# A change to a kernel

A Trainium2 kernel in raw Bass for eight cores. Each change is traced through the code before it is run; then its result is given, and at the end why.

## The inputs

From the reference program:

~~~python
kernel_name = 'mk_sandwich_d1_jaxref_4096_87aedc'
def setup_inputs(seed: int = 0):
    np.random.seed(seed)
    _w = jnp.asarray
    def _L0_attn_setup():
        import jax, jax.numpy as jnp
        import numpy as np
        BLOCK_H = 32
        BLOCK_W = 32
        N_FEAT = 4096
        K_FEAT = 4096
        key = jax.random.key(seed)
        k1, k2, k3 = jax.random.split(key, 3)
        data = jax.random.normal(k1, (4, 1024, K_FEAT), dtype=jnp.float32)
        weight = jax.random.normal(k2, (N_FEAT, K_FEAT), dtype=jnp.float32) * 0.02
        nb, kb = (N_FEAT // BLOCK_H, K_FEAT // BLOCK_W)
        block_pattern = jax.random.randint(k3, (nb, kb), 0, 2, dtype=jnp.int32)
        mask = jnp.repeat(jnp.repeat(block_pattern, BLOCK_H, axis=0), BLOCK_W, axis=1)
        return {'data': data, 'weight': weight, 'mask': mask}
    _L0_attn_in = _L0_attn_setup()
    def _L0_ffn_setup():
        import jax, jax.numpy as jnp
        import numpy as np
        N_EXPERTS = 28
        TOP_K = 2
        RANK = 8
        LORA_ALPHA = 16
        SCALING = LORA_ALPHA / RANK
        TEMP = 1.0
        key = jax.random.key(seed)
        ks = jax.random.split(key, 5)
        B, S, D_IN, D_OUT = (4, 2048, 4096, 4096)
        x = jax.random.normal(ks[0], (B, S, D_IN), dtype=jnp.float32)
        base_W = jax.random.normal(ks[1], (D_OUT, D_IN), dtype=jnp.float32) * (1.0 / np.sqrt(D_IN))
        gate_W = jax.random.normal(ks[2], (N_EXPERTS, D_IN), dtype=jnp.float32) * (1.0 / np.sqrt(D_IN))
        lora_A = jax.random.normal(ks[3], (N_EXPERTS, RANK, D_IN), dtype=jnp.float32) * (1.0 / np.sqrt(D_IN))
        lora_B = jax.random.normal(ks[4], (N_EXPERTS, D_OUT, RANK), dtype=jnp.float32) * 0.01
        return {'x': x, 'base_W': base_W, 'gate_W': gate_W, 'lora_A': lora_A, 'lora_B': lora_B}
    _L0_ffn_in = _L0_ffn_setup()
    _d = {
        "L0_attn_data": _L0_attn_in["data"],
        "L0_attn_weight": _L0_attn_in["weight"],
        "L0_attn_mask": _L0_attn_in["mask"],
        "L0_ffn_base_W": _L0_ffn_in["base_W"],
        "L0_ffn_gate_W": _L0_ffn_in["gate_W"],
        "L0_ffn_lora_A": _L0_ffn_in["lora_A"],
        "L0_ffn_lora_B": _L0_ffn_in["lora_B"],
    }
    _x0 = _d["L0_attn_data"]
    _d["L0_attn_data"] = jax.random.normal(jax.random.fold_in(jax.random.key(seed), 1), (1, 16384, 4096), dtype=_x0.dtype)
    del _x0
    return _d
~~~

## The kernel

This version passes the check below. Parts that the changes do not touch are left out, as marked.

~~~python
import numpy as np
import ml_dtypes
import concourse.bass as bass
import concourse.mybir as mybir
from concourse.bass_utils import run_bass_kernel_spmd
F32 = mybir.dt.float32
BF16 = mybir.dt.bfloat16
I32 = mybir.dt.int32
AF = mybir.ActivationFunctionType
ALU = mybir.AluOpType
AX = mybir.AxisListType
NEG_BIG = -1e30
EPS = 1e-5
RSQRT_SEED = 1597463007.0
D = 4096
T = 2048
NT = 16
KC = 32
SW = 512
NW = 256
# ... lines 21 to 23 left out
AGW = ER + NE
SCALING = 2.0
SLOT = 16 * SW
G0 = list(range(0, 8))
# ... lines 28 to 33 stand in the diff
        self.nw = nw
        self.col = col
        self.pieces = pieces
        self.tiles = tiles
# ... lines 38 to 49 stand in the diff
    for w, tiles in [(w, G0) for w in range(7)] + [(7, ALL)] + [
# ... lines 51 to 61 left out
JA, AG_ITEM, JB = jobs()
LAST_ITEM = JB[-2].pieces[1][0]
# ... lines 64 to 76 stand in the diff
            ages = {w: max(i for i in range(item) if slot_of[i] == w) for w in range(3)}
# ... lines 78 to 80 left out
    for item, where in enumerate(slot_of):
        same = [i for i in range(item) if slot_of[i] == where]
        out.append((where, same[-1] if same else None, len(same)))
# ... lines 84 to 116 stand in the diff
                yield "th", None, [t]
# ... lines 118 to 121 left out
    for job in JB[:8]:
        for sub in job.subs[:2]:
# ... lines 124 to 131 left out
    for sub in JB[7].subs[2:]:
        yield "tg", None, sub
        yield "b", JB[7], sub
    for job in JB[8:-2]:
        for sub in job.subs:
            yield "b", job, sub
    for job in JB[-2:]:
# ... lines 139 to 141 left out
        for job in JB[-2:]:
            yield "b", job, [t]
def narrow(job):
    return job.nw == NW
def direct(job):
    return job in JB[-2:]
class Count:
    def __init__(self):
        self.unit_free = []
# ... lines 151 to 155 left out
        self.rows_done = {}
# ... lines 157 to 163 stand in the diff
                self.rows_done[kind, tiles[0]] = ev
# ... lines 165 to 174 left out
            else:
                for t in tiles:
                    ev += 1
# ... lines 178 to 185 stand in the diff
                    self.mm_of[kind, job.n0, t] = m
                if tiles[-1] == job.tiles[-1]:
                    if len(job.pieces) == 2:
                        first += 1
                        self.item_free[job.pieces[0][0]] = ("ra", first)
# ... lines 191 to 201 stand in the diff
    ag = agf.reshape(KC, 128, AGW).transpose(1, 0, 2)
    lbf = np.zeros((256, D), dtype=f)
    lbf[:ER] = loraB.transpose(0, 2, 1).reshape(ER, D)
# ... lines 205 to 212 stand in the diff
                lb=c(lb, dtype=f).reshape(8, 128, 2 * SW),
                id=idm)
def build(nc, io):
    x_ap, xp_ap, y_ap = io["x"], io["xp"], io["y"]
    wtn, wtw, mk, bw = io["wtn"], io["wtw"], io["mk"], io["bw"]
    ag, lb, id_ap = io["ag"], io["lb"], io["id"]
    stg = {"a": nc.dram_tensor("stga", [NT, 128, D], BF16).ap(),
           "b": nc.dram_tensor("stgb", [NT, 128, D], BF16).ap()}
# ... lines 221 to 223 left out
    sb = lambda name, shape, dt: st_.enter_context(nc.sbuf_tensor(name, shape, dt))
    sem = lambda name: st_.enter_context(nc.semaphore(name))
# ... lines 226 to 255 stand in the diff
        return sst[:, off[name] + i:off[name] + i + n]
    def G(name, i=0, n=1):
        return gx[:, goff[name] + i:goff[name] + i + n]
    def slot(t):
        return xT[:, t * D:(t + 1) * D]
    def lhsT(t, k):
        return xT[:, t * D + k * 128:t * D + (k + 1) * 128]
    def slot3(t):
        return slot(t).rearrange("p (k z) -> p k z", k=KC, z=128)
    def wslot(item, n=SLOT):
        where = PLACE[item][0]
        if where == LAST_SLOT:
            return xT[:, 6 * D:8 * D]
# ... lines 269 to 287 stand in the diff
        b = n % NXR
        return misc[:, b * 2048:(b + 1) * 2048].bitcast(F32)
# ... lines 290 to 295 stand in the diff
    def lbt(j):
# ... lines 297 to 309 left out
    OUT = out_buffers()
    def fo(n):
# ... lines 312 to 321 stand in the diff
    s_x1w = pair("s_x1w"); c_tg = sem("c_tg")
    s_z = [sem(f"s_z{i}") for i in range(3)]
    s_fx = [sem(f"s_fx{i}") for i in range(3)]
    s_out = [sem(f"s_out{i}") for i in range(4)]
# ... lines 326 to 336 stand in the diff
            eng.wait_ge(free_sem[what], n)
# ... lines 338 to 342 left out
    NPIECE = 64
    with nc.Block() as block:
        @block.gpsimd
# ... lines 346 to 356 stand in the diff
                    g.wait_ge(c_mm, CNT.mm_of["b", JB[7].n0, G0[-1]])
                elif before is not None:
                    what, n = CNT.item_free[before]
                    g.wait_ge(free_sem[what], n)
# ... lines 361 to 371 stand in the diff
                    g.wait_ge(c_mm, CNT.jobs_out["b", before.n0,
                                                 before.tiles[-1]])
                else:
                    g.wait_ge(c_mr, NPIECE)
                g.dma_start(lbt(j), lb[JB[j].n0 // SW]).then_inc(s_lb[j % 2], 16)
            def b_piece(j, h):
                item = JB[j].pieces[h][0]
                weights(item, wslot(item), bw[JB[j].n0 // SW][h])
            def b_job(j):
# ... lines 381 to 416 stand in the diff
                a_piece(JA[j], 1)
# ... lines 418 to 431 left out
            b_piece(n - 1, 1)
# ... lines 433 to 449 stand in the diff
            def load_xr(t, c):
                n = t * 4 + c
# ... lines 452 to 457 stand in the diff
                                         c * 1024:(c + 1) * 1024]
# ... lines 459 to 502 left out
        def _(pe):
# ... lines 504 to 506 left out
            def bank(n):
                return ps[n % BANKS]
            def piece_ready(kind, item):
# ... lines 510 to 512 left out
                if kind == "a":
                    pe.wait_ge(c_wm, item + 1)
                else:
                    where, _, uses = PLACE[item]
                    pe.wait_ge(s_w[where], 16 * (uses + 1))
            def token_ready(kind, t):
# ... lines 519 to 525 stand in the diff
                for i, t in enumerate(tiles):
                    z8 = (t % 8) * 256
                    for c in range(2):
                        z = (c * 4 + i) * 128
                        ins = pe.transpose(
                            bank(n)[:].bitcast(BF16)[:, z:z + 128],
# ... lines 532 to 565 stand in the diff
                elif kind == "h":
# ... lines 567 to 575 left out
                    ins.then_inc(c_hs, 1)
                    u += 1
                else:
# ... lines 579 to 581 left out
                    for h, (item, k0, k1) in enumerate(job.pieces):
# ... lines 583 to 588 left out
                        for i, t in enumerate(tiles):
# ... lines 590 to 599 left out
                            if last and low:
                                wait_use(pe, s_lb, j)
                                if ("g", t) not in seen:
                                    seen.add(("g", t))
                                    pe.wait_ge(c_ev, CNT.rows_done["tg", t])
# ... lines 605 to 610 left out
                            if last:
                                ins.then_inc(c_mm, 1)
# ... lines 613 to 633 stand in the diff
                sc.wait_ge(c_ev, CNT.sub_done["b", t])
                for q in range(2):
                    n = 2 * t + q
                    b, uses = OUT[n]
                    if uses:
                        sc.wait_ge(s_out[b], 16 * uses)
# ... lines 640 to 648 stand in the diff
                if kind == "tg":
                    tg += 1
                    sc.wait_ge(c_tg, tg)
                    z = (tiles[0] % 8) * 128
                    sc.activation(
# ... lines 654 to 656 left out
                            "p (k z) -> p k z", k=2, z=512),
# ... lines 658 to 667 stand in the diff
                        sc.activation(slot(t)[:, q * 1024:(q + 1) * 1024],
                                      ps[u % BANKS][:].bitcast(BF16), AF.Copy
# ... lines 670 to 678 stand in the diff
                        sc.wait_ge(c_d, t // 4 + 1)
                        sc.activation(G("e", 0, 4), G("d", 0, 4), AF.Exp
                                      ).then_inc(c_e, 1)
                    u += 1
# ... lines 683 to 689 stand in the diff
                        if direct(job):
# ... lines 691 to 699 stand in the diff
                        sc.activation(p, p, AF.Square,
                                      accum_out=qcol[:, col:col + 1]
                                      ).then_inc(c_ev, 1)
                        ev += 1
                        u += 1
                        if direct(job):
# ... lines 706 to 708 left out
                                final(t - 1)
# ... lines 710 to 729 stand in the diff
            def vf(ins):
                ins.then_inc(c_v, 1)
                nv["n"] += 1
            def vw():
                v.wait_ge(c_v, nv["n"])
            def rsqrt(out, n):
                vw()
                vf(v.tensor_scalar(S("hv", 0, n), S("v1", 0, n), -0.5, None,
                                   ALU.mult))
                vf(v.tensor_scalar(out.bitcast(I32), S("v1", 0, n).bitcast(I32),
                                   -0.5, RSQRT_SEED, ALU.mult, ALU.add))
                for _ in range(3):
                    vw()
                    vf(v.tensor_tensor(S("t4", 0, n), out, out, ALU.mult))
                    vw()
                    vf(v.tensor_tensor(S("t4", 0, n), S("t4", 0, n),
                                       S("hv", 0, n), ALU.mult))
                    vw()
                    vf(v.scalar_tensor_tensor(out, S("t4", 0, n), 1.5, out,
# ... lines 749 to 758 stand in the diff
                                    AX.X, ALU.add).then_inc(c_mr, 1)
                v.wait_ge(c_mr, q0 + n)
                vf(v.tensor_scalar(bm[:, 2 * q0:2 * (q0 + n)],
                                   msum[:, 2 * q0:2 * (q0 + n)], 0.0, None,
                                   ALU.is_gt))
            def masked(job, h):
                item, k0, k1 = job.pieces[h]
                w3 = wslot(item).rearrange("p (k n) -> p k n", k=k1 - k0,
                                           n=job.nw)
# ... lines 768 to 775 stand in the diff
                        c = job.n0 // 32 + b
                        ins = v.tensor_scalar(w3[:, p0:p1, b * 32:(b + 1) * 32],
# ... lines 778 to 793 stand in the diff
                def cols(a):
                    return a[:, t0 * NCA:(t0 + n) * NCA].rearrange(
                        "p (t c) -> p t c", t=n, c=NCA)[:, :, 0:nc_]
                vf(v.tensor_reduce(S("asum", 0, n), cols(acol), AX.X, ALU.add))
                vf(v.tensor_reduce(S("qsum", 0, n), cols(qcol), AX.X, ALU.add))
                vw()
                vf(v.tensor_scalar(S("mu", 0, n), S("asum", 0, n), 1.0 / D,
                                   None, ALU.mult))
                vw()
                vf(v.tensor_tensor(S("t4", 0, n), S("mu", 0, n),
                                   S("mu", 0, n), ALU.mult))
                vw()
                vf(v.scalar_tensor_tensor(S("v1", 0, n), S("qsum", 0, n),
                                          1.0 / D, S("t4", 0, n), ALU.mult,
# ... lines 808 to 816 stand in the diff
                                              S("t4", 0, n), ALU.max, ALU.add))
                else:
                    vf(v.tensor_scalar(S("v1", 0, n), S("v1", 0, n), 0.0, EPS,
                                       ALU.max, ALU.add))
                rsqrt(S(rname, t0, n), n)
                vw()
                vf(v.scalar_tensor_tensor(S(mname, t0, n), S("mu", 0, n), -1.0,
                                          S(rname, t0, n), ALU.mult, ALU.mult))
                vw()
                return n
            def between(t):
# ... lines 828 to 831 left out
                for c in range(4):
# ... lines 833 to 838 left out
                    v.scalar_tensor_tensor(yc, yc, S("rA", t), xr(n), ALU.mult,
                                           ALU.add).then_inc(c_x1, 1)
# ... lines 841 to 847 left out
                vf(v.tensor_scalar(S("v1"), S("mv", 2 * (t % 2) + 1), EPS, None,
                                   ALU.add))
                rsqrt(S("r1", t % 2), 1)
                vw()
            def rows(t):
                wait_use(v, s_x1w, t)
# ... lines 854 to 868 stand in the diff
                    lg = S("lg", i * NE, NE)
                    v.wait_ge(c_hs, t + 1)
# ... lines 871 to 950 left out
            def last(t):
                v.wait_ge(s_fx[t % 3], 16 * (t // 3 + 1))
                for q in range(2):
                    n = 2 * t + q
                    v.wait_ge(c_fa, n - 15)
                    v.tensor_tensor(fo(n), fo(n),
                                    fx(t)[:, 2048 * q:2048 * (q + 1)],
# ... lines 958 to 1012 stand in the diff
# ... lines 1013 to 1029 left out
def kernel(L0_attn_data, L0_attn_weight, L0_attn_mask, L0_ffn_base_W,
           L0_ffn_gate_W, L0_ffn_lora_A, L0_ffn_lora_B):
    n_cores = 8
# ... lines 1033 to 1039 stand in the diff
        np.asarray(L0_ffn_base_W, dtype=np.float32),
        np.asarray(L0_ffn_gate_W, dtype=np.float32),
        np.asarray(L0_ffn_lora_A, dtype=np.float32),
        np.asarray(L0_ffn_lora_B, dtype=np.float32))
# ... lines 1044 to 1046 left out
    io["x"] = nc.dram_tensor("x", [T, D], F32, kind="ExternalInput").ap()
    io["xp"] = nc.dram_tensor("xp", [T, D], F32, kind="ExternalInput").ap()
    io["y"] = nc.dram_tensor("y", [T, D], F32, kind="ExternalOutput").ap()
    for nm, dt_ in (("wtn", F32), ("wtw", F32), ("mk", I32), ("bw", F32),
                    ("ag", F32), ("lb", F32), ("id", BF16)):
        io[nm] = nc.dram_tensor(nm, list(host[nm].shape), dt_,
# ... lines 1053 to 1063 left out
~~~

## The check

Each version is built for the chip and then run in the instruction-level simulator with its race detector on. The run must end, and the outputs must be finite and agree with the reference within bounds. A version can fail by a data race, a semaphore race, a deadlock, NaN or inf, wrong values, a read of memory that it has not written, or a refusal by the build. The simulator fills memory that was never written with NaN and refuses most reads of bytes that still belong to an earlier tile.

## Change 1, to the kernel above

~~~diff
--- before.py
+++ after.py
@@ -28,6 +28,7 @@
 G1 = list(range(8, 16))
 ALL = G0 + G1
 BANKS = 8
+NARROW = 4
 class Job:
     def __init__(self, n0, nw, col, pieces, tiles, sub=4):
         self.n0 = n0
@@ -38,12 +39,12 @@
         self.subs = [tiles[i:i + sub] for i in range(0, len(tiles), sub)]
 def jobs():
     a, b, n = [], [], 0
-    for j in range(2):
+    for j in range(NARROW):
         a.append(Job(j * NW, NW, j, [(n, 0, 32)], ALL))
         n += 1
-    for w, tiles in ((1, ALL), (2, ALL), (3, ALL), (4, G0), (5, G0), (6, G0),
+    for w, tiles in ((2, ALL), (3, ALL), (4, G0), (5, G0), (6, G0),
                      (7, ALL), (6, G1), (5, G1), (4, G1)):
-        a.append(Job(w * SW, SW, w + 1, [(n, 0, 16), (n + 1, 16, 32)], tiles))
+        a.append(Job(w * SW, SW, w + 2, [(n, 0, 16), (n + 1, 16, 32)], tiles))
         n += 2
     ag = [n]
     n += 1
@@ -64,13 +65,11 @@
 MISC_SLOT = 3
 LAST_SLOT = 4
 def places():
-    last_misc = JA[7].pieces[1][0]
+    last_misc = JA[8].pieces[1][0]
     slot_of = []
     for item in range(LAST_ITEM):
-        if item < 2:
-            slot_of.append(item)
-        elif item < last_misc:
-            slot_of.append([MISC_SLOT, 2, 0, 1][(item - 2) % 4])
+        if item < last_misc:
+            slot_of.append([0, 1, 2, MISC_SLOT][item % 4])
         elif item == last_misc:
             slot_of.append(MISC_SLOT)
         else:
@@ -84,33 +83,32 @@
     return out, last_misc
 PLACE, LAST_MISC = places()
 PACE = {2: (7, 11), 3: (7, 15), 4: (6, 11), 5: (6, 15), 6: (5, 11), 7: (5, 15)}
-NCA = 9
+NCA = 10
 NCB = 8
-WARM_TO = 5
-WARM = 16
-SHARED = 7
-AHEAD = 8
-BACKLOG = {7: [0, 1, 2, 3], 9: [4, 5, 6, 7], 11: [8, 9], 13: [10, 11],
-           15: [12, 13, 14, 15]}
+FIRST = """s0 0.0 s1 s2 1.0 s3 2.0 3.0 0.1 1.1 2.1 s4 3.1 s5 4.0 s6 4.1 s7 5.0
+5.1 6.0 6.1 7.0 7.1 0.2 1.2 2.2 s8 3.2 4.2 s9 5.2 s10 6.2 7.2 s11 8.0 8.1 s12
+9.0 9.1 s13 10.0 10.1 s14 11.0 11.1 s15 12.0 8.2 13.0 9.2 14.0 10.2 15.0 12.1
+13.1 14.1 15.1 11.2 12.2 13.2 14.2 15.2""".split()
 BEHIND = ({2: [0], 3: [1], 4: [2], 5: [3, 4], 6: [5], 7: [6, 7]},
           {3: [8], 4: [9], 5: [10], 6: [11, 12], 7: [13], 8: [14], 9: [15]})
 def steps():
-    done = 1
-    yield "tp", None, [0]
-    for t in range(NT):
-        while done < NT and done <= t + (1 if t < 4 else 2):
-            yield "tp", None, [done]
-            done += 1
-        yield "a", JA[0], [t]
-        for e in BACKLOG.get(t, []):
-            yield "a", JA[1], [e]
-    for job in JA[2:8]:
-        for sub in job.subs:
+    for word in FIRST:
+        if word[0] == "s":
+            yield "sm", None, [int(word[1:])]
+        else:
+            t, c = word.split(".")
+            yield "a", JA[int(c)], [int(t)]
+    for sub in JA[3].subs:
+        yield "a", JA[3], sub
+    for job in JA[4:9]:
+        for i, sub in enumerate(job.subs):
             yield "a", job, sub
-    for sub in JA[8].subs[:2]:
-        yield "a", JA[8], sub
+            if job in JA[4:6] and i % 2:
+                yield "vs", None, [4 * (2 * JA.index(job) - 8 + i // 2)]
+    for sub in JA[9].subs[:2]:
+        yield "a", JA[9], sub
     n = 0
-    for job in JA[8:]:
+    for job in JA[9:]:
         for sub in job.subs[-2:]:
             yield "a", job, sub
             for t in BEHIND[0].get(n, []):
@@ -157,7 +155,11 @@
         self.mm_of = {}
         ev = hu = m = first = st = 0
         for kind, job, tiles in steps():
-            if kind in ("tp", "th"):
+            if kind == "sm":
+                self.unit_free.append(("r0", tiles[0] + 1))
+            elif kind == "vs":
+                self.unit_free.append(("v0", tiles[0] // 4 + 1))
+            elif kind == "th":
                 for _ in range(4):
                     ev += 1
                     self.unit_free.append(("ev", ev))
@@ -178,8 +180,7 @@
                     m += 1
                     self.unit_free.append(("ev", ev))
                     self.out_of[kind, job.n0, t] = ev
-                    if not narrow(job) or m % 2:
-                        st += 1
+                    st += 1
                     if not direct(job):
                         self.store_of[kind, t] = st - 1
                     self.sub_done[kind, t] = ev
@@ -191,11 +192,22 @@
                     self.item_free[job.pieces[-1][0]] = ("mm", m)
                     self.jobs_out[kind, job.n0, tiles[-1]] = m
 CNT = Count()
+def units_of(what):
+    out, n = {}, 0
+    for kind, job, tiles in steps():
+        if kind == what:
+            out[tiles[0]] = n
+        n += (4 if kind == "th" else
+              1 if kind in ("tg", "sm", "vs") else len(tiles))
+    return out
+SUM_UNIT = units_of("sm")
+VAR_UNIT = units_of("vs")
 def host_layouts(W, mask, baseW, gateW, loraA, loraB):
     f = np.float32
     wp = W.reshape(8, SW, 128, 32).transpose(0, 2, 3, 1)
-    wtn = np.stack([wp[0][:, :, j * NW:(j + 1) * NW] for j in range(2)])
-    wtw = wp[1:].reshape(7, 128, 2, 16, SW).transpose(0, 2, 1, 3, 4)
+    wtn = np.stack([wp[j // 2][:, :, j % 2 * NW:(j % 2 + 1) * NW]
+                    for j in range(NARROW)])
+    wtw = wp[2:].reshape(6, 128, 2, 16, SW).transpose(0, 2, 1, 3, 4)
     mk = mask.reshape(8, 16, 32, 128, 32).transpose(0, 3, 1, 2, 4)
     bw = baseW.reshape(8, SW, 2, 16, 128).transpose(0, 2, 4, 3, 1)
     agf = np.concatenate([loraA.reshape(ER, D).T, gateW.T], axis=1)
@@ -205,8 +217,8 @@
     lb = lbf.reshape(2, 128, 8, SW).transpose(2, 1, 0, 3)
     idm = np.asarray(np.eye(128).astype(ml_dtypes.bfloat16))
     c = np.ascontiguousarray
-    return dict(wtn=c(wtn, dtype=f).reshape(2, 128, 32 * NW),
-                wtw=c(wtw, dtype=f).reshape(7, 2, 128, 16 * SW),
+    return dict(wtn=c(wtn, dtype=f).reshape(NARROW, 128, 32 * NW),
+                wtw=c(wtw, dtype=f).reshape(6, 2, 128, 16 * SW),
                 mk=c(mk, dtype=np.int32).reshape(8, 128, 16 * 1024),
                 bw=c(bw, dtype=f).reshape(8, 2, 128, 16 * SW),
                 ag=c(ag, dtype=f).reshape(128, KC * AGW),
@@ -226,30 +238,33 @@
     pair = lambda n: [sem(n + "0"), sem(n + "1")]
     xT = sb("xT", [128, NT * D], BF16)
     ring = sb("ring", [128, 3 * SLOT], BF16)
-    misc = sb("misc", [128, 12288], BF16)
+    misc = sb("misc", [128, 16384], BF16)
     evs = sb("evs", [128, 2 * 1024], BF16)
-    reg = sb("reg", [128, 4096], BF16)
+    reg = misc[:, 12288:16384]
+    ones = sb("ones", [128, 128], BF16)
+    sqp = sb("sqp", [128, 4 * 128], F32)
+    sqt = sb("sqt", [128, 128], F32)
     ident = sb("ident", [128, 128], BF16)
     acol = sb("acol", [128, NT * NCA], F32)
     qcol = sb("qcol", [128, NT * NCA], F32)
     bm = sb("bm", [128, 128], F32)
     msum = sb("msum", [128, 128], F32)
     bst = sb("bst", [128, 48], F32)
-    sst = sb("sst", [128, 600], F32)
+    sst = sb("sst", [128, 560], F32)
     ps = [st_.enter_context(nc.psum_tensor(f"ps{i}", [128, 512], F32))
           for i in range(BANKS)]
     off = {}
     cur = 0
-    for name, n in (("mv", 4), ("v1", 4), ("hv", 4), ("t4", 4), ("mv0", 2 * NT),
-                    ("nm0", NT), ("asum", 4), ("qsum", 4), ("mu", 4),
+    for name, n in (("mv", 4), ("v1", 4), ("hv", 4), ("t4", 4), ("v0", NT),
+                    ("one", 1), ("asum", 4), ("qsum", 4), ("mu", 4),
                     ("rA", NT), ("mrA", NT), ("r1", 2), ("fr", 1), ("rB", NT),
                     ("mrB", NT), ("lg", 4 * NE), ("m8", 32), ("i1", 8),
                     ("i2", 8), ("z1", NE), ("z2", NE), ("k1", 4 * NE),
                     ("k2", 4 * NE)):
         off[name] = cur
         cur += n
-    assert cur <= 600
-    gx = sb("gx", [128, 64], F32)
+    assert cur <= 560
+    gx = sb("gx", [128, 36], F32)
     goff = {"d": 0, "e": 4, "o": 8, "p1": 12, "p2": 16, "t": 20, "c1": 24,
             "c2": 28, "t3": 32}
     def S(name, i=0, n=1):
@@ -269,19 +284,16 @@
         if where == MISC_SLOT:
             return misc[:, 0:n]
         return ring[:, where * SLOT:where * SLOT + n]
-    XSET = [0, 1, 2] * 4 + [0, 1, 0, 1]
+    XSET = [0, 1, 2, 3, 0, 1, 2, 3, 0, 1, 2, 4, 0, 2, 4, 0]
     def xprev(t):
         same = [e for e in range(t) if XSET[e] == XSET[t]]
         return same[-1] if same else None
     def xuse(t):
         return sum(XSET[e] == XSET[t] for e in range(t))
-    LAST_IN_MISC = max(t for t in range(NT) if XSET[t] == 0)
-    LAST_IN_RING = max(t for t in range(NT) if XSET[t] == 1)
-    assert LAST_IN_MISC == 14 and LAST_IN_RING == 15
     def xf(t):
-        return (misc[:, 0:8192], ring[:, 2 * SLOT:3 * SLOT], xT[:, 12 * D:14 * D])[XSET[t]].bitcast(F32)
-    def xn(t):
-        return (misc[:, 8192:12288], slot(15), slot(14))[XSET[t]]
+        return (misc[:, 0:8192], xT[:, 12 * D:14 * D], xT[:, 14 * D:16 * D],
+                ring[:, 2 * SLOT:3 * SLOT], misc[:, 8192:16384])[XSET[t]].bitcast(F32)
+    sqb = misc[:, 8192:12288].bitcast(F32)
     NXR = 5
     hfb = misc[:, 10240:12288]
     def xr(n):
@@ -290,6 +302,8 @@
     def mpiece(q):
         if q < 8:
             return xT[:, 8 * D + q * 2048:8 * D + (q + 1) * 2048]
+        if q < 16:
+            return misc[:, 8192 + (q % 4) * 2048:8192 + (q % 4 + 1) * 2048]
         return reg[:, (q % 2) * 2048:(q % 2 + 1) * 2048]
     def hbt(g):
         return reg[:, 0:2048] if g == 0 else misc[:, 0:2048]
@@ -312,10 +326,11 @@
         b = OUT[n][0]
         z = misc[:, 2048 + 4096 * b:2048 + 4096 * (b + 1)] if b < 2 else slot(n // 2)
         return z.bitcast(F32)
-    s_w = [sem(f"s_w{i}") for i in range(5)]; s_wa = sem("s_wa")
+    s_w = [sem(f"s_w{i}") for i in range(5)]
+    s_na = [sem(f"s_na{i}") for i in range(NARROW)]
     s_m = pair("s_m"); s_lb = pair("s_lb")
-    s_x = [sem(f"s_x{i}") for i in range(3)]
-    s_me = [sem(f"s_me{i}") for i in range(8)]
+    s_x = [sem(f"s_x{i}") for i in range(5)]
+    s_me = [sem(f"s_me{i}") for i in range(16)]
     s_st = [sem(f"s_st{i}") for i in range(4)]; s_id = sem("s_id")
     s_y = [sem(f"s_y{i}") for i in range(2)]
     s_xr = [sem(f"s_xr{i}") for i in range(NXR)]
@@ -326,11 +341,13 @@
     c_fr = sem("c_fr"); c_fa = sem("c_fa")
     c_tp = sem("c_tp"); c_mm = sem("c_mm"); c_hs = sem("c_hs")
     c_ra = sem("c_ra"); c_ev = sem("c_ev"); c_hu = sem("c_hu")
-    c_xn = sem("c_xn"); c_xq = sem("c_xq"); c_r0 = sem("c_r0"); c_mr = sem("c_mr")
+    c_xc = sem("c_xc"); c_sm = sem("c_sm"); c_r0 = sem("c_r0"); c_mr = sem("c_mr")
+    c_on = sem("c_on"); c_sq = sem("c_sq"); c_sr = sem("c_sr"); c_vs = sem("c_vs")
+    c_v0 = sem("c_v0"); c_sa = sem("c_sa")
     c_wm = sem("c_wm"); c_v = sem("c_v"); c_x1 = sem("c_x1")
     c_h = sem("c_h"); c_d = sem("c_d")
     c_e = sem("c_e"); c_y = sem("c_y")
-    free_sem = {"ev": c_ev, "hu": c_hu, "hs": c_hs, "ra": c_ra, "mm": c_mm}
+    free_sem = {"r0": c_r0, "v0": c_v0, "ev": c_ev, "hu": c_hu, "hs": c_hs, "ra": c_ra, "mm": c_mm}
     def wait_bank(eng, u):
         if u >= BANKS:
             what, n = CNT.unit_free[u - BANKS]
@@ -346,11 +363,32 @@
         def _(g):
             def mask_of(q0, n):
                 for q in range(q0, q0 + n):
-                    if q >= 10:
-                        g.wait_ge(c_mr, q - 1)
+                    if q == 12:
+                        g.wait_ge(c_r0, max(t for t in range(NT) if XSET[t] == 4) + 1)
+                    if q >= 16:
+                        g.wait_ge(c_mr, max(q - 1, 16))
                     g.dma_start(mpiece(q), mk[q // 8][:, (q % 8) * 2048:
                                                       (q % 8 + 1) * 2048]
-                                ).then_inc(s_me[q] if q < 8 else s_m[q % 2], 16)
+                                ).then_inc(s_me[q] if q < 16 else s_m[q % 2], 16)
+            def token_rows(t):
+                if xprev(t) is not None:
+                    g.wait_ge(c_r0, xprev(t) + 1)
+                elif XSET[t] == 4:
+                    g.wait_ge(c_mr, 12)
+                g.dma_start(xf(t), xp_ap[t * 128:(t + 1) * 128, :]
+                            ).then_inc(s_x[XSET[t]], 16)
+            def columns(c):
+                item = JA[c].pieces[0][0]
+                where, _, uses = PLACE[item]
+                w = wslot(item)
+                if c == 2:
+                    g.wait_ge(c_r0, max(t for t in range(NT) if XSET[t] == 3) + 1)
+                if c == 3:
+                    g.wait_ge(c_r0, max(t for t in range(NT) if XSET[t] == 0) + 1)
+                g.dma_start(w[:, 0:SLOT // 2], wtn[c][:, 0:SLOT // 2]
+                            ).then_inc(s_na[c], 16)
+                g.dma_start(w[:, SLOT // 2:SLOT], wtn[c][:, SLOT // 2:SLOT]
+                            ).then_inc(s_w[where], 16)
             def weights(item, dst, src):
                 where, before, _ = PLACE[item]
                 if item == LAST_ITEM:
@@ -361,11 +399,7 @@
                 g.dma_start(dst, src).then_inc(s_w[where], 16)
             def a_piece(job, h):
                 item = job.pieces[h][0]
-                if job.nw == NW:
-                    src = wtn[job.n0 // NW]
-                else:
-                    src = wtw[job.n0 // SW - 1][h]
-                weights(item, wslot(item), src)
+                weights(item, wslot(item), wtw[job.n0 // SW - 2][h])
             def low_rank(j):
                 if j >= 2:
                     before = JB[j - 2]
@@ -381,36 +415,28 @@
                 low_rank(j)
                 b_piece(j, 0)
                 b_piece(j, 1)
-            def normalised(t):
-                g.wait_ge(c_r0, t + 1)
-                g.wait_ge(c_tp, 4 * (xprev(t) + 1))
-                g.tensor_scalar(xn(t)[:, 2048:4096], xf(t)[:, 2048:4096],
-                                S("nm0", t), None, ALU.add).then_inc(c_xq, 1)
+            token_rows(0)
             mask_of(0, 4)
-            g.dma_start(ring[:, 0:SLOT // 2], wtn[0][:, 0:SLOT // 2]).then_inc(s_wa, 16)
-            g.dma_start(ring[:, SLOT // 2:SLOT], wtn[0][:, SLOT // 2:SLOT]
-                        ).then_inc(s_w[0], 16)
-            for t in range(NT):
-                if t == 3:
-                    mask_of(4, 4)
-                    a_piece(JA[1], 0)
-                if t >= SHARED:
-                    normalised(t)
-                if t == 4:
-                    mask_of(8, 2)
-                if t in (8, 10, 12):
-                    mask_of(t + 2, 2)
-                if t == LAST_IN_MISC:
-                    g.wait_ge(c_xn, LAST_IN_MISC + 1)
-                    g.wait_ge(c_xq, LAST_IN_MISC + 1 - SHARED)
-                    a_piece(JA[2], 0)
-            g.wait_ge(c_xn, LAST_IN_RING + 1)
-            g.wait_ge(c_xq, LAST_IN_RING + 1 - SHARED)
-            a_piece(JA[2], 1)
+            columns(0)
+            for t in range(1, 4):
+                token_rows(t)
+            mask_of(4, 4)
+            columns(1)
+            for t in range(4, 8):
+                token_rows(t)
+            mask_of(8, 4)
+            columns(2)
+            for t in range(8, NT):
+                token_rows(t)
+            mask_of(12, 4)
+            columns(3)
             mask_of(16, 8)
-            a_piece(JA[3], 0)
-            made = 24
-            for j in range(3, len(JA)):
+            a_piece(JA[4], 0)
+            a_piece(JA[4], 1)
+            mask_of(24, 8)
+            a_piece(JA[5], 0)
+            made = 32
+            for j in range(5, len(JA)):
                 if made < NPIECE:
                     mask_of(made, 8)
                     made += 8
@@ -433,17 +459,6 @@
         @block.sync
         def _(sy):
             sy.dma_start(ident[:], id_ap).then_inc(s_id, 16)
-            for t in range(NT):
-                if xprev(t) is not None:
-                    sy.wait_ge(c_xn, xprev(t) + 1)
-                    if xprev(t) >= SHARED:
-                        sy.wait_ge(c_xq, xprev(t) + 1 - SHARED)
-                if t == 1:
-                    sy.wait_ge(s_me[2], 16)
-                if t == 2:
-                    sy.wait_ge(s_w[0], 16)
-                sy.dma_start(xf(t), xp_ap[t * 128:(t + 1) * 128, :]
-                             ).then_inc(s_x[XSET[t]], 16)
             def load_y(t):
                 wait_store(sy, CNT.store_of["a", t])
                 sy.dma_start(slot(t), stg["a"][t]).then_inc(s_y[t % 2], 16)
@@ -452,6 +467,8 @@
                 if n == 0:
                     what, m = CNT.item_free[LAST_MISC]
                     sy.wait_ge(free_sem[what], m)
+                if n == 4:
+                    sy.wait_ge(c_sr, 2 * NT)
                 if n >= NXR:
                     sy.wait_ge(c_x1, n - NXR + 1)
                 sy.dma_start(xr(n), x_ap[t * 128:(t + 1) * 128,
@@ -519,7 +536,10 @@
                 if (kind, t) in seen:
                     return
                 seen.add((kind, t))
-                pe.wait_ge(c_ev, CNT.rows_done["tp" if kind == "a" else "th", t])
+                if kind == "a":
+                    pe.wait_ge(c_r0, t + 1)
+                else:
+                    pe.wait_ge(c_ev, CNT.rows_done["th", t])
             def turn_gated(n, tiles):
                 pe.wait_ge(c_hu, tiles[-1] + 1)
                 wait_bank(pe, n)
@@ -532,34 +552,42 @@
                             hfb[:, z8 + c * 128:z8 + (c + 1) * 128],
                             ident[:])
                 ins.then_inc(c_tg, 1)
-            def warm(n):
-                wait_bank(pe, n)
-                for k in range(WARM):
-                    pe.matmul(bank(n)[:], lhsT(0, k), slot(0)[:, 0:512],
-                              start=True, stop=True)
             gated = None
             for kind, job, tiles in steps():
                 if kind == "tg":
                     gated = (u, tiles)
                     u += 1
-                elif kind in ("tp", "th"):
+                elif kind == "sm":
                     t = tiles[0]
-                    if kind == "tp":
-                        if t == 0:
-                            pe.wait_ge(s_id, 16)
-                        pe.wait_ge(c_xn, t + 1)
-                        rows = xn(t)
-                    else:
-                        pe.wait_ge(c_h, t + 1)
-                        rows = slot(t)
+                    if t == 0:
+                        pe.wait_ge(c_on, 2)
+                    pe.wait_ge(c_xc, t + 1)
+                    wait_bank(pe, u)
+                    for k in range(KC):
+                        ins = pe.matmul(bank(u)[:, 0:128], ones[:], lhsT(t, k),
+                                        start=(k == 0), stop=(k == KC - 1))
+                    ins.then_inc(c_sm, 1)
+                    u += 1
+                elif kind == "vs":
+                    pe.wait_ge(c_sa, tiles[0] + 4)
+                    wait_bank(pe, u)
+                    for i in range(4):
+                        ins = pe.matmul(bank(u)[:, i:i + 1],
+                                        sqp[:, i * 128:(i + 1) * 128], S("one"),
+                                        start=True, stop=True)
+                    ins.then_inc(c_vs, 1)
+                    u += 1
+                elif kind == "th":
+                    t = tiles[0]
+                    if t == 0:
+                        pe.wait_ge(s_id, 16)
+                    pe.wait_ge(c_h, t + 1)
                     for q in range(4):
                         wait_bank(pe, u)
-                        if kind == "tp" and q == 2 and t >= SHARED:
-                            pe.wait_ge(c_xq, t + 1 - SHARED)
                         for k in range(8):
                             ins = pe.transpose(
                                 bank(u)[:].bitcast(BF16)[:, k * 128:(k + 1) * 128],
-                                rows[:, (8 * q + k) * 128:(8 * q + k + 1) * 128],
+                                slot(t)[:, (8 * q + k) * 128:(8 * q + k + 1) * 128],
                                 ident[:])
                         ins.then_inc(c_tp, 1)
                         u += 1
@@ -613,21 +641,30 @@
                             elif tiles[-1] == job.tiles[-1] and t == tiles[-1]:
                                 ins.then_inc(c_ra, 1)
                     u += len(tiles)
-                    if job is JA[0] and tiles[0] <= WARM_TO:
-                        warm(u)
         @block.scalar
         def _(sc):
             u = 0
             tp = 0
             m = 0
             ev = 0
-            def normalised(t):
-                sc.wait_ge(c_r0, t + 1)
-                if xprev(t) is not None:
-                    sc.wait_ge(c_tp, 4 * (xprev(t) + 1))
-                n = 2048 if t >= SHARED else D
-                sc.activation(xn(t)[:, 0:n], xf(t)[:, 0:n], AF.Identity,
-                              bias=S("nm0", t)).then_inc(c_xn, 1)
+            def rounded(t):
+                sc.wait_ge(s_x[XSET[t]], 16 * (xuse(t) + 1))
+                if t == 8:
+                    sc.wait_ge(c_mr, 8)
+                if t == 12:
+                    sc.wait_ge(c_r0, max(e for e in range(NT) if XSET[e] == 1) + 1)
+                if t == 14:
+                    sc.wait_ge(c_r0, max(e for e in range(NT) if XSET[e] == 2) + 1)
+                sc.activation(slot(t), xf(t), AF.Copy).then_inc(c_xc, 1)
+            def squares(n):
+                t, h = n // 2, n % 2
+                sc.wait_ge(c_r0, NT)
+                if n == 0:
+                    sc.wait_ge(c_mr, 16)
+                else:
+                    sc.wait_ge(c_sr, n)
+                sc.activation(sqb, slot(t)[:, 2048 * h:2048 * (h + 1)], AF.Square
+                              ).then_inc(c_sq, 1)
             def final(t):
                 sc.wait_ge(c_fr, t - 7)
                 sc.wait_ge(s_z[t % 3], 16 * (t // 3 + 1))
@@ -640,9 +677,7 @@
                     sc.activation(fo(n), fz(t)[:, 2048 * q:2048 * (q + 1)],
                                   AF.Identity, bias=S("mrB", t),
                                   scale=S("rB", t)).then_inc(c_fa, 1)
-            def ahead(t):
-                return min(t + 1 if t < AHEAD else t + 2, NT - 1)
-            normalised(0)
+            rounded(0)
             tg = 0
             d = 0
             for kind, job, tiles in steps():
@@ -658,10 +693,14 @@
                         AF.Copy).then_inc(c_ev, 1)
                     ev += 1
                     u += 1
-                elif kind in ("tp", "th"):
+                elif kind == "sm":
+                    if tiles[0] + 1 < NT:
+                        rounded(tiles[0] + 1)
+                    u += 1
+                elif kind == "vs":
+                    u += 1
+                elif kind == "th":
                     t = tiles[0]
-                    if kind == "tp" and 8 <= t < 12:
-                        sc.wait_ge(c_mr, 2 * (t - 7))
                     for q in range(4):
                         tp += 1
                         sc.wait_ge(c_tp, tp)
@@ -670,9 +709,6 @@
                                       ).then_inc(c_ev, 1)
                         ev += 1
                         u += 1
-                    if kind == "tp":
-                        for e in range(ahead(t - 1) + 1, ahead(t) + 1):
-                            normalised(e)
                 elif kind == "h":
                     t = tiles[0]
                     if t % 4 == 3:
@@ -683,7 +719,6 @@
                 else:
                     for t in tiles:
                         col = t * NCA + job.col
-                        half = m % 2 if narrow(job) else 0
                         m += 1
                         sc.wait_ge(c_mm, m)
                         p = ps[u % BANKS][:, 0:job.nw]
@@ -691,9 +726,9 @@
                             sc.wait_ge(c_y, 2 * (t - 2))
                             out = fz(t)[:, job.n0:job.n0 + job.nw]
                         else:
-                            if half == 0 and d >= 4:
+                            if d >= 4:
                                 sc.wait_ge(s_st[d % 4], 16 * (d // 4))
-                            e0 = (d % 4) * SW + half * NW
+                            e0 = (d % 4) * SW
                             out = evs[:, e0:e0 + job.nw]
                         sc.activation(out, p, AF.Copy,
                                       accum_out=acol[:, col:col + 1])
@@ -710,20 +745,15 @@
                             if job is JB[-1] and t == G1[-1]:
                                 final(t)
                             continue
-                        if narrow(job) and half == 0:
-                            first = t
-                            continue
-                        if narrow(job):
-                            src = evs[:, e0 - NW:e0 + NW].rearrange(
-                                "p (a n) -> p a n", a=2, n=NW)
-                            dst = stg[kind][first:t + 1, :,
-                                            job.n0:job.n0 + NW].transpose([1, 0, 2])
-                        else:
-                            src = evs[:, e0:e0 + SW]
-                            dst = stg[kind][t][:, job.n0:job.n0 + SW]
+                        src = evs[:, e0:e0 + job.nw]
+                        dst = stg[kind][t][:, job.n0:job.n0 + job.nw]
                         sc.wait_ge(c_ev, ev)
                         sc.dma_start(dst, src).then_inc(s_st[d % 4], 16)
                         d += 1
+                        if job in JA[4:6] and (t // 4) % 2 == 0:
+                            e = 16 * (JA.index(job) - 4) + 8 * (t // 8) + 2 * (t % 4)
+                            squares(e)
+                            squares(e + 1)
         @block.vector
         def _(v):
             nv = {"n": 0}
@@ -749,10 +779,10 @@
                                               ALU.add, ALU.mult))
             def mask_of(q0, n):
                 for q in range(q0, q0 + n):
-                    if q < 8:
+                    if q < 16:
                         v.wait_ge(s_me[q], 16)
                     else:
-                        v.wait_ge(s_m[q % 2], 16 * (q // 2 - 3))
+                        v.wait_ge(s_m[q % 2], 16 * (q // 2 - 7))
                     v.tensor_reduce(msum[:, 2 * q:2 * q + 2],
                                     mpiece(q).rearrange("p (b z) -> p b z",
                                                         b=2, z=1024),
@@ -768,8 +798,8 @@
                 where, _, uses = PLACE[item]
                 vw()
                 parts = [(0, k1 - k0, s_w[where], 16 * (uses + 1))]
-                if item == 0:
-                    parts = [(0, 16, s_wa, 16), (16, 32, s_w[0], 16)]
+                if narrow(job):
+                    parts = [(0, 16, s_na[item], 16), (16, 32, s_w[where], 16)]
                 for p0, p1, signal, value in parts:
                     v.wait_ge(signal, value)
                     for b in range(job.nw // 32):
@@ -778,16 +808,31 @@
                                               w3[:, p0:p1, b * 32:(b + 1) * 32],
                                               bm[:, c:c + 1], None, ALU.mult)
                 ins.then_inc(c_wm, 1)
-            def token_stats(t):
-                v.wait_ge(s_x[XSET[t]], 16 * (xuse(t) + 1))
-                for c in range(8):
-                    vf(v.bn_stats(bst[:, 6 * c:6 * c + 6],
-                                  xf(t)[:, 512 * c:512 * (c + 1)]))
-                vw()
-                vf(v.bn_aggr(S("mv0", 2 * t, 2), bst[:]))
-                vw()
-                v.tensor_scalar(S("nm0", t), S("mv0", 2 * t), -1.0, None,
-                                ALU.mult).then_inc(c_r0, 1)
+            def centred(t):
+                v.wait_ge(c_sm, t + 1)
+                v.scalar_tensor_tensor(
+                    slot3(t), ps[SUM_UNIT[t] % BANKS][:, 0:128].unsqueeze(1
+                                                       ).to_broadcast([128, KC, 128]),
+                    -1.0 / D, xf(t).rearrange("p (k z) -> p k z", k=KC, z=128),
+                    ALU.mult, ALU.add).then_inc(c_r0, 1)
+            def square_sums(g4):
+                for n in range(8 * g4, 8 * g4 + 8):
+                    i, h = (n // 2) % 4, n % 2
+                    if n % 8 == 0 and g4:
+                        v.wait_ge(c_vs, g4)
+                    v.wait_ge(c_sq, n + 1)
+                    sums = sqp[:, i * 128:(i + 1) * 128]
+                    v.tensor_reduce(sqt[:] if h else sums,
+                                    sqb.rearrange("p (k z) -> p z k", k=16, z=128),
+                                    AX.X, ALU.add).then_inc(c_sr, 1)
+                    if h:
+                        v.wait_ge(c_sr, n + 1)
+                        v.tensor_tensor(sums, sums, sqt[:], ALU.add).then_inc(c_sa, 1)
+                        v.wait_ge(c_sa, n // 2 + 1)
+            def first_var(g4):
+                v.wait_ge(c_vs, g4 + 1)
+                v.tensor_scalar(S("v0", 4 * g4, 4), ps[VAR_UNIT[4 * g4] % BANKS][:, 0:4],
+                                1.0 / D, None, ALU.mult).then_inc(c_v0, 1)
             def out_stats(kind, tiles, nc_, rname, mname):
                 v.wait_ge(c_ev, CNT.sub_done[kind, tiles[-1]])
                 t0, n = tiles[0], len(tiles)
@@ -808,9 +853,8 @@
                                           ALU.subtract))
                 vw()
                 if kind == "a":
-                    var0 = S("mv0", 2 * t0, 2 * n).rearrange(
-                        "p (t c) -> p t c", t=n, c=2)[:, :, 1:2]
-                    vf(v.tensor_scalar(S("t4", 0, n).unsqueeze(2), var0, EPS,
+                    v.wait_ge(c_v0, 4)
+                    vf(v.tensor_scalar(S("t4", 0, n), S("v0", t0, n), EPS,
                                        EPS * EPS, ALU.mult, ALU.add))
                     vw()
                     vf(v.scalar_tensor_tensor(S("v1", 0, n), S("v1", 0, n), 0.0,
@@ -854,15 +898,7 @@
                 v.tensor_scalar(slot(t), slot(t), S("mv", 2 * (t % 2)),
                                 S("r1", t % 2), ALU.subtract,
                                 ALU.mult).then_inc(c_h, 1)
-            def unit_of_h():
-                out, n = {}, 0
-                for kind, job, tiles in steps():
-                    if kind == "h":
-                        out[tiles[0]] = n
-                    n += (4 if kind in ("tp", "th") else
-                          1 if kind == "tg" else len(tiles))
-                return out
-            hu = unit_of_h()
+            hu = units_of("h")
             def gates(tiles):
                 for i, t in enumerate(tiles):
                     p = ps[hu[t] % BANKS]
@@ -958,55 +994,72 @@
                                     ALU.add).then_inc(c_y, 1)
             vf(v.memset(S("i1", 0, 8), NEG_BIG))
             vf(v.memset(S("i2", 0, 8), NEG_BIG))
-            token_stats(0)
-            mask_of(0, 4)
-            token_stats(1)
+            v.memset(ones[:], 1.0).then_inc(c_on, 1)
+            v.memset(S("one"), 1.0).then_inc(c_on, 1)
+            mask_of(0, 1)
+            centred(0)
+            mask_of(1, 3)
             masked(JA[0], 0)
-            token_stats(2)
+            centred(1)
+            centred(2)
             mask_of(4, 2)
-            token_stats(3)
-            mask_of(6, 1)
-            token_stats(4)
-            mask_of(7, 1)
-            token_stats(5)
-            token_stats(6)
+            centred(3)
+            mask_of(6, 2)
             masked(JA[1], 0)
-            for t in range(7, NT):
-                token_stats(t)
-                if t in (8, 10, 12, 14):
-                    mask_of(t, 2)
+            for t in range(4, 7):
+                centred(t)
+            mask_of(8, 4)
+            centred(7)
             masked(JA[2], 0)
-            masked(JA[2], 1)
+            for t in range(8, NT):
+                centred(t)
+            mask_of(12, 4)
+            masked(JA[3], 0)
             mask_of(16, 8)
-            masked(JA[3], 0)
+            masked(JA[4], 0)
+            masked(JA[4], 1)
             mask_of(24, 8)
-            made = 32
-            for j in range(3, 8):
-                masked(JA[j], 1)
-                masked(JA[j + 1], 0)
-                if made < NPIECE:
-                    mask_of(made, 8)
-                    made += 8
+            masked(JA[5], 0)
+            square_sums(0)
+            mask_of(32, 8)
+            masked(JA[5], 1)
+            first_var(0)
+            square_sums(1)
+            first_var(1)
+            masked(JA[6], 0)
+            mask_of(40, 8)
+            masked(JA[6], 1)
+            square_sums(2)
+            first_var(2)
+            square_sums(3)
+            first_var(3)
+            masked(JA[7], 0)
+            mask_of(48, 8)
+            masked(JA[7], 1)
+            masked(JA[8], 0)
+            mask_of(56, 8)
             masked(JA[8], 1)
             masked(JA[9], 0)
+            masked(JA[9], 1)
+            masked(JA[10], 0)
             between(0)
             between(1)
             rows(0)
-            masked(JA[9], 1)
+            masked(JA[10], 1)
             between(2)
             rows(1)
-            masked(JA[10], 0)
+            masked(JA[11], 0)
             between(3)
             rows(2)
             between(4)
             rows(3)
-            masked(JA[10], 1)
-            masked(JA[11], 0)
+            masked(JA[11], 1)
+            masked(JA[12], 0)
             between(5)
             rows(4)
             between(6)
             rows(5)
-            masked(JA[11], 1)
+            masked(JA[12], 1)
             between(7)
             rows(6)
             rows(7)
@@ -1033,7 +1086,7 @@
     x = np.ascontiguousarray(
         np.asarray(L0_attn_data, dtype=np.float32).reshape(-1, D))
     xp = np.ascontiguousarray(
-        x.reshape(-1, 128, 32).transpose(0, 2, 1)).reshape(-1, D)
+        x.reshape(-1, 128, 128, 32).transpose(0, 2, 3, 1)).reshape(-1, D)
     host = host_layouts(
         np.asarray(L0_attn_weight, dtype=np.float32),
         np.asarray(L0_attn_mask, dtype=np.int32),
~~~

### Trace

1. The diff, in order.
 - `NARROW = 4`: JA[0..3] are 256 wide (items 0–3) and JA[4..] are 512 wide. `col` becomes `w + 2`, and `NCA` 10.
 - `places()` cycles slots 0, 1, 2, MISC up to `last_misc`.
 - `FIRST` replaces the old opening of the schedule, with the new kind "sm"; the new kind "vs" comes in `steps()`; PE transposes "tp" go.
 - `Count` gains `r0` and `v0` frees; stores are no longer paired.
 - `xp` is laid out transposed by the host; `wtn`/`wtw` are re-split.
 - `misc` grows to 16384 and `reg` becomes its tail. `ones`, `sqp`, `sqt` are new; `sst` is 560, `gx` 36.
 - `XSET` has 5 buffers; `mpiece` has three ranges.
 - Token loads move from sync to gpsimd.
 - ScalarE: `rounded`, `squares`. VectorE: `centred`, `square_sums`, `first_var`. The VectorE order is rewritten.

2. Space, per partition. `misc` grows 8192 B and the separate `reg` (8192 B) goes. Added: `ones` 256, `sqp` 2048, `sqt` 512, `acol`+`qcol` 128. Removed: `sst` 160, `gx` 112. Net growth is 2672 B. Printed total: xT 131072, ring 49152, misc 32768, evs 4096, ones 256, sqp 2048, sqt 512, ident 256, acol and qcol 1280, bm and msum 1024, bst 192, sst 2240, gx 144: 225040 B. The Trainium skill gives 224 KiB = 229376 active, about 208 KiB (212992) after descriptor scratch. The old total, 222368, already exceeded 212992 and passed, so that carveout is not fully taken in this build. Room to 229376 is 4336 B. The buffers in left-out lines cannot be added; the old version bounds them only from above.

3. `sst` count: 4·4 + v0 16 + one 1 + 12 + 32 + r1 2 + fr 1 + 32 + lg 4·NE + m8 32 + 16 + 2·NE + 8·NE. The fixed part is 160, and 14·28 = 392 gives 552 ≤ 560. `gx` uses indices up to 35. Closed.

4. Host layouts. For token tile t, `xp` row p and column k·128+z hold x[token z, p·32+k]: `reshape(-1,128,128,32)` is (tile, z, p, k) and the transpose gives (tile, p, k, z). `lhsT(t,k)` then has partition p, column z, feature 32p+k. `wp = W.reshape(8,SW,128,32).transpose(0,2,3,1)` has the same feature rule. `wtn[j]` takes `wp[j//2]`, columns (j%2)·256, so output j·256. `wp[2:]` is six wide blocks and `wtw[job.n0//SW - 2]` matches. Closed.

5. Columns and order of output. `col` runs 0–3, then w+2 from 4 to 9: ten columns, `NCA` 10. Can `acol` be double written? For G0, w = 2,3,4,5,6,7; for G1 the same set. Each once. Whether the out_stats call passes ten depends on left-out lines that may use `NCA`.

6. FIRST. Sums s0–s15 each appear once. Column 0 tokens 0–15 all appear. Column 1: 0–7, 8.1, 9.1, 10.1, 11.1, 12.1, 13.1, 14.1, 15.1. Column 2: 0.2, 1.2, 2.2, 3.2, 4.2, 5.2, 6.2, 7.2, 8.2, 9.2, 10.2, 11.2, 12.2 to 15.2. Complete. `tiles[-1] == job.tiles[-1]` is meant to mark the job's end; is token 15 last in each? Column 0: 15.0 last. Column 1: 15.1 after 14.1. Column 2: 15.2 last. Item frees come out right.

7. Slots. Items 0–3 go to ring 0, 1, 2, misc; JA[4] items 4, 5 to ring 0, 1; JA[5] items 6, 7 to ring 2, misc. JA[8] is w=6 (items 12, 13), so `last_misc` = 13; 13 % 4 = 1, yet forced to MISC. Item 11 was MISC; its predecessor is found by `same`. Item 12 sits in slot 0. Closed.

8. Token buffers. XSET 0: misc 0–8192, tokens 0, 4, 8, 12, 15. Set 1: xT slots 12, 13, tokens 1, 5, 9. Set 2: slots 14, 15, tokens 2, 6, 10, 13. Set 3: ring 2, tokens 3, 7. Set 4: misc 8192–16384, tokens 11, 14. Actual list [0,1,2,3,0,1,2,3,0,1,2,4,0,2,4,0]: token 13 is set 2, 14 is set 4, 15 is set 0. `rounded(12)` writes slot 12 and waits for token 9 centred (c_r0 ≥ 10). Slot 13 is written by `rounded(13)`, later. `rounded(14)` writes slot 14 and waits for the last set 2 token, 13: c_r0 ≥ 14. Slot 15 follows. `rounded(8)` writes slots 8–11 over mask pieces 0–7: c_mr ≥ 8. Closed.

9. Deadlock in the opening. GpSimd: token 0, masks 0–3, columns 0, tokens 1–3, masks 4–7, columns 1, tokens 4–7 (waits c_r0 1..4), masks 8–11, columns 2 (c_r0 ≥ 8), tokens 8–15, masks 12–15, columns 3. VectorE: centred(3) needs c_sm 4, hence s3 on PE. Before s3 in FIRST: 0.0, 1.0, needing c_wm 1, given by masked(JA[0]) before centred(1). PE order s0, 0.0, s1: 0.0 needs c_wm 1, which follows centred(0) on VectorE, fine. s4 comes after 0.1, 1.1, 2.1, needing c_wm 2; masked(JA[1]) precedes centred(4) and follows centred(3). s3 precedes 0.1. s8 follows 0.2, 1.2, 2.2, needing c_wm 3: masked(JA[2]) follows centred(7), and its columns wait c_r0 ≥ 8. s7 precedes 0.2. Token 11 waits c_mr 12, from mask_of(8,4) before centred(7). Masks 12–15 wait c_r0 ≥ 15 (token 14). Columns 3 waits c_r0 ≥ 16. No cycle here.

10. Banks and ScalarE. `rounded(t+1)` is issued at the "sm" of t. rounded(12) is issued at s11 and waits for its load and for c_r0 10. At s13, rounded(14) waits c_r0 14, needing s13 on PE. Unit of s13: its bank predecessor is eight units earlier. Units: s0..s11 occupy 12, and before s13 the preceding eight are 8.0, 8.1, s12, 9.0, 9.1, s13 and so on; the eighth back from s13 (10.0, 10.1 also precede) is s11, freed by r0. ScalarE evictions before that are issued earlier in its order. Closed. `centred` reads PSUM as one input and SBUF as the other, legal; the bank then frees by r0.

11. `centred(t)` writes slot(t) in place of the bf16 copy after c_sm, which all 32 sum matmuls precede. The mean uses rounded data while f32 `xf` is centred: the error is small. c_xc is awaited through c_sm. First reads of `ones` wait c_on 2, which also covers `S("one")`.

12. `squares`. `sqb` is misc 8192–12288, 2048 f32. Earlier users: tokens 11, 14 (c_r0 ≥ 16) and mask pieces 8, 9, 12 and 13 (c_mr ≥ 16). Mask pieces from 16 use `reg`, misc 12288–16384; `q >= 16` waits c_mr ≥ 16, so pieces 14, 15 are read. Is the MISC slot 0–8192 apart? Yes. `xr` buffers run 0–10240; xr 4 overlaps and waits c_sr 32. Is `hfb` at 10240 later? Its writer follows the first stage, and square_sums ends earlier on VectorE.

13. Does `squares` stall against VectorE? For job 4, subs 0 and 2 (t//4 even: tokens 0–3, 8–11): e = 8·(t//8)+2·(t%4), 0–7 then 8–15; job 5 gives 16–31. e//2 is 0–15, in order. squares(n) waits c_sr ≥ n, given by square_sums. VectorE reaches square_sums(0) after masked(JA[5],0), item 6 in slot 2, which needs item 2 freed (JA[2] end); mask_of(24,8) needs only c_mr. masked(JA[5],1) is item 7 in MISC, needing JA[3] finished, which precedes JA[4]. square_sums(1) needs squares 8–15 in JA[4] sub 2. masked(JA[6],0), item 8 in slot 0, needs item 4 freed, the end of JA[4]'s first half: "ra". Of the weights JA[4]'s last sub needs only items 4, 5; its last bank also waits for first_var(0), which comes before masked(JA[6],0) on VectorE. Then PE "vs" after subs 1 and 3 of job 4: i odd gives 4·(0+0)=0, 4·(0+1)=4, waiting c_sa 4 and 8. first_var frees bank v0.

14. VectorE then waits masked(JA[6],0), mask_of(40,8), masked(JA[6],1): item 9, slot 1, frees at JA[4]'s end. square_sums(2) needs squares 16–23 in JA[5] sub 0. PE's JA[5] needs c_wm for items 6, 7, already given. Gpsimd order from JA[5]: masks 32–39, then piece (JA[5],1), presumably; VectorE has mask_of(32,8) before masked(JA[5],1). Masks 40 on go with later j, matching. GpSimd mask 32 waits c_mr 31, reached before. No cycle.

15. vs matmul: f32 `sqp` stationary, f32 [128,1] moving, N=1 into a bank, each start=True on a different column; nothing accumulates, so bit clearing is harmless. sqp reuse waits c_vs g4. `sqt` is written by the next odd reduction after c_sa. The sqp group sums 128 partitions of per-partition squares: correct variance numerator.

16. `s_m[q%2]` threshold 16·(q//2−7): q=16 gives 16, q=17 gives 16. Each piece q from 16 on waits c_mr max(q−1, 16), so one is outstanding per parity. s_na and s_w thresholds: item 0 in slot 0, uses 0, 16. Sound.

17. The stores: `st` counts each eviction and `d` likewise, evs offset (d%4)·SW. `acol` accumulates without padding change. A narrow source of 256 columns goes to its own DRAM columns. Consistent. c_v0 ≥ 4 precedes out_stats' read of `v0`, written by VectorE with the signal awaited.

18. Forecast: no fault was found. The riskiest new access is `squares` writing `sqb` over misc that held tokens 11 and 14 and mask pieces 8, 9, 12 and 13; `sc.wait_ge(c_r0, NT)` with `sc.wait_ge(c_mr, 16)` closes it. What remains open is the SBUF total and the left-out lines. A pass is expected.

Verdict before the run: it passes the check (chance of passing: 71 in 100).

### Result

The version passed the check. It also gave the right result on a Trainium2 chip.

## Why change 1 passed

A near version failed with a data race:

~~~text
RaceCondition: Single-core race (core 0)
READ(sqp) without proper synchronization with prior op WRITE(sqp) which is DVE instruction #184, but this READ is only synchronized with DVE instructions through #183.
Prior Instruction I-14765 : DVE TensorTensor out=[dt.float32@sqp_set+384:[[512, 128], [1, 128]]] in=[dt.float32@sqp_set+384:[[512, 128], [1, 128]], dt.float32@sqt_set:[[128, 128], [1, 128]]] op=AluOpType.add  update:S[c_v]++1
[cut]
~~~

From that version to this one:

~~~diff
--- before.py
+++ after.py
@@ -344,5 +344,5 @@
     c_xc = sem("c_xc"); c_sm = sem("c_sm"); c_r0 = sem("c_r0"); c_mr = sem("c_mr")
     c_on = sem("c_on"); c_sq = sem("c_sq"); c_sr = sem("c_sr"); c_vs = sem("c_vs")
-    c_v0 = sem("c_v0")
+    c_v0 = sem("c_v0"); c_sa = sem("c_sa")
     c_wm = sem("c_wm"); c_v = sem("c_v"); c_x1 = sem("c_x1")
     c_h = sem("c_h"); c_d = sem("c_d")
@@ -570,5 +570,5 @@
                     u += 1
                 elif kind == "vs":
-                    pe.wait_ge(c_sr, 2 * (tiles[0] + 4))
+                    pe.wait_ge(c_sa, tiles[0] + 4)
                     wait_bank(pe, u)
                     for i in range(4):
@@ -828,6 +828,6 @@
                     if h:
                         v.wait_ge(c_sr, n + 1)
-                        vf(v.tensor_tensor(sums, sums, sqt[:], ALU.add))
-                        vw()
+                        v.tensor_tensor(sums, sums, sqt[:], ALU.add).then_inc(c_sa, 1)
+                        v.wait_ge(c_sa, n // 2 + 1)
             def first_var(g4):
                 v.wait_ge(c_vs, g4 + 1)
@@ -1022,21 +1022,21 @@
             masked(JA[5], 0)
             square_sums(0)
+            mask_of(32, 8)
             masked(JA[5], 1)
             first_var(0)
             square_sums(1)
-            mask_of(32, 8)
             first_var(1)
             masked(JA[6], 0)
+            mask_of(40, 8)
             masked(JA[6], 1)
             square_sums(2)
-            mask_of(40, 8)
             first_var(2)
             square_sums(3)
-            mask_of(48, 8)
             first_var(3)
             masked(JA[7], 0)
+            mask_of(48, 8)
             masked(JA[7], 1)
+            masked(JA[8], 0)
             mask_of(56, 8)
-            masked(JA[8], 0)
             masked(JA[8], 1)
             masked(JA[9], 0)
~~~

The risky place is the handover of `sqp` from VectorE to the PE. For each token `square_sums` makes two `tensor_reduce` instructions, each adding to `c_sr`, and then the add that completes `sqp`: `v.tensor_tensor(sums, sums, sqt[:], ALU.add).then_inc(c_sa, 1)`. The four "vs" matmuls read one 128-column block each, behind `pe.wait_ge(c_sa, tiles[0] + 4)`. Token t's add brings `c_sa` to t + 1, so the group of tokens 0–3 waits for 4 and covers the add of token 3.

In the near version the PE waited with `pe.wait_ge(c_sr, 2 * (tiles[0] + 4))`. For the first group that is 8, met by the reduction n = 7; the add comes after it and signalled only `c_v`. The message fits: the prior write is an add at `sqp_set+384`, the block i = 3, with `S[c_v]++1`, and the read is ordered only through #183, that last reduction, while the add is #184: in the printed code 172 VectorE instructions precede `square_sums(0)`, which issues twelve. The message does not name the reader; in the printed code the only reader of `sqp` outside VectorE is the "vs" matmul, which takes it as its stationary operand.

The moved `mask_of` lines do not touch `sqp` and mend another fault, which this message does not report. In the near version's order VectorE waits in `masked(JA[5], 1)` for weights that GpSimd issues only after mask pieces 32–39, and piece 34 waits for `c_mr` 33, which VectorE would give only later.

The deciding rule comes from the code and the message: the wait must cover the last write, as an increment on the last writer does and one on an instruction before it does not. The Trainium skill's PSUM page agrees that an update attached to an instruction fires on its completion.

The trace in hindsight. The forecast was right. Step 13 came nearest with "waiting c_sa 4 and 8", but neither it nor step 15 said that the add, and not the reduction, raises `c_sa`; step 18 chose `sqb` as the riskiest access instead.

Step 10 is false: "(10.0, 10.1 also precede) is s11, freed by r0". In `FIRST`, 10.0 and 10.1 follow s13. Counting back from s13 gives 9.1, 9.0, s12, 8.1, 8.0, s11, 7.2, 6.2: s11 is sixth, and the eighth is 6.2, freed by "ev". That eviction precedes on ScalarE, so the conclusion stands.

Two smaller slips change no conclusion. In step 8 `rounded(8)` writes only slot 8; slots 9–11 are written by the calls that follow it. In step 17 `d` does not count each eviction as `st` does: a direct job reaches `continue` before `d += 1`, but the direct jobs come last in `steps`.

Steps 5 and 12 (the `hfb` writer) rested on left-out lines. The "presumably" of step 14 was not needed: `a_piece(JA[j], 1)` is printed directly after the masks of that loop. The pass settles that the build accepts the space left open in step 2.

To carry over. When a result is built by several VectorE instructions and handed to the PE, check that the wait of the PE covers the last instruction that writes the operand: an increment on an instruction before it does not, and the count must reach that write.
